# A change to a kernel

A Trainium2 kernel in raw Bass. Each change is traced through the code before it is run; then its result is given, and at the end why.

## The inputs

The reference program's inputs, by name, type and shape:

~~~text
x: float32 [2, 1024, 256]
ctx_1024: float32 [2, 77, 256]
mask_Bx1xS2_bk0: bool [2, 1, 77]
mask_BxSxS2_ik0: int32 [2, 1024, 77]
g_xattn: float32 [2]
g_ffn: float32 [2]
L0_xattn_W_out: float32 [256, 256]
L0_xattn_scale: float32 []
L0_xattn_log_C: float32 []
L0_ffn_router_w: float32 [8, 256]
L0_ffn_w1: float32 [256, 3072]
L0_ffn_w2: float32 [3072, 256]
L1_xattn_W_kv: float32 [256, 512]
L1_xattn_b_kv: float32 [512]
L1_xattn_W_q: float32 [256, 256]
L1_xattn_b_q: float32 [256]
L1_xattn_W_o: float32 [256, 256]
L1_xattn_b_o: float32 [256]
L1_ffn_U1: float32 [256, 64]
L1_ffn_V1: float32 [64, 1024]
L1_ffn_b1: float32 [1024]
L1_ffn_U2: float32 [1024, 64]
L1_ffn_V2: float32 [64, 256]
L1_ffn_b2: float32 [256]
~~~

## The kernel

This version passes the check below. Parts that the changes do not touch are left out, as marked.

~~~python
# ... lines 1 to 4 stand in the diff
F32R = mybir.dt.float32r
BF16 = mybir.dt.bfloat16
I32 = mybir.dt.int32
U8 = mybir.dt.uint8
ALU = mybir.AluOpType
ACT = mybir.ActivationFunctionType
AX = mybir.AxisListType
P = 128
B, S, E = 2, 1024, 256
H, DH = 16, 16
KEYS = 77
G = 2
HG = H // G
PAIRS = HG // 2
KM = P // 2
KL = KEYS - KM
RL = KL * HG
NC = PAIRS + 1
ROWS = KEYS * HG
T = 512
NT = T // P
NB = S // T
BL = B * NB
KE = E // P
WIDTHS = [256] * 4 + [512] * 4
NX = len(WIDTHS)
# ... lines 31 to 35 left out
RANK = 64
# ... lines 37 to 39 left out
EPS = 1e-5
CG = G * NC
SC, DEN, TURN, OUT, PRJ = (0, 1), (2, 3), 4, (5, 6), (7, 3)
# ... lines 43 to 55 stand in the diff
    return (1, 2, 0)[n % 3] if part == LAST else (1, 2, 0, 3)[n % 4]
def output_banks(part, n):
    return (5, 6) if n % 2 == 0 else (7, 3) if part == LAST or (part == FIRST and n < 5) else (4, 7)
# ... lines 59 to 62 left out
def flamingo(nc, x, ctx_rows, ctx_t, mask0, mask1, gates, logc, scale0, w_out_t, router_t, w1, w2, wk, wv, bk, bv,
             wq, bq, wo, bo, u1, v1, b1, u2, v2, b2, consts, out):
    stack = ExitStack()
    with stack:
        def sb(name, shape, dt=F32):
            return stack.enter_context(nc.sbuf_tensor(name, shape, dt))
        def sem(name):
# ... lines 70 to 76 stand in the diff
        minus_half, eps_sb = sb("minus_half", [P, NT]), sb("eps_sb", [P, NT])
        unit_raw = sb("unit_raw", [P, 2, KE + UC, UW])
        unit_h, unit_l = sb("unit_h", [P, 2, KE + UC, UW], F32R), sb("unit_l", [P, 2, KE + UC, UW], F32R)
        rt_raw, rth, rtl = sb("rt_raw", [P, KE, NX]), sb("rth", [P, KE, NX], F32R), sb("rtl", [P, KE, NX], F32R)
        w_out_sb, wo_sb = sb("w_out_sb", [P, KE, E]), sb("wo_sb", [P, KE, E])
        wqh, wql = sb("wqh", [P, KE, E], F32R), sb("wql", [P, KE, E], F32R)
# ... lines 83 to 94 stand in the diff
        ebias = sb("ebias", [P, B, 2])
        mbias = sb("mbias", [P, BL * NT, KEYS], BF16)
        mbT = sb("mbT", [KEYS, B * S], BF16)
        kdh, kdl = sb("kdh", [P, B, G, ROWS], F32R), sb("kdl", [P, B, G, ROWS], F32R)
        vd = sb("vd", [P, 2 * B, 2, E])
        xs = sb("xs", [P, BL * NT, E])
# ... lines 101 to 105 left out
        pr, gl = work[:], work[:, 0:4, :]
        ur, hf = work[:, 0:4, :], work[:, 4:8, :]
        wide = unit_raw[:].rearrange("p s k n -> p (s k n)")
        mask1_sb = wide[:, 0:BL * NT * KEYS].bitcast(I32).rearrange("p (t n) -> p t n", n=KEYS)
        wq_raw = wide[:, 3 * T:4 * T].rearrange("p (k n) -> p k n", k=KE)
        wide = xs[:, 2 * NT:, :].rearrange("p t n -> p (t n)")
        minus_raw, key_raw = wide[0:32, 0:G * ROWS], wide[0:KEYS, G * ROWS:(G + 1) * ROWS]
        v1_raw = work[:, 8:10, :].rearrange("p a n -> p (a n)")
# ... lines 114 to 120 stand in the diff
        hh, hl = (split[:, n].rearrange("p a g n -> p (a g) n") for n in range(2))
        ph, pl = split[:, 0, :, 0], split[:, 1, :, 0]
        mx, mxl, mxs = sb("mx", [P, NT, H]), sb("mxl", [P, NT, H]), sb("mxs", [P, NT, 2, H])
# ... lines 124 to 129 stand in the diff
        def tile_of(banks, t):
            return bank[:, banks[t // 2], (t % 2) * E:(t % 2 + 1) * E]
        gates_loaded, gates_ready = sem("gates_loaded"), sem("gates_ready")
        consts_loaded, context_loaded, weights_loaded = sem("consts_loaded"), sem("context_loaded"), sem("weights_loaded")
        vd_loaded, mask1_loaded = sem("vd_loaded"), sem("mask1_loaded")
        x_loaded = [sem(f"x_loaded{i}") for i in range(BL)]
        cleared, ready, pool_ready = sem("cleared"), sem("ready"), sem("pool_ready")
        keys_split, keys_act = sem("keys_split"), sem("keys_act")
        kd_ready, vd_ready = [sem(f"kd_ready{l}") for l in range(2 * B)], sem("vd_ready")
        carried, carried_pool, chain = sem("carried"), sem("carried_pool"), sem("chain")
        kv_done, kv_copied = sem("kv_done"), sem("kv_copied")
        unit_loaded = [sem("unit_loaded0"), sem("unit_loaded1")]
        unit_high, unit_low = sem("unit_high"), sem("unit_low")
        stat, aggr, vare, rstd_done, xn_done = sem("stat"), sem("aggr"), sem("vare"), sem("rstd_done"), sem("xn_done")
        turned, turned_high, turned_low = sem("turned"), sem("turned_high"), sem("turned_low")
        scored = [sem("scored0"), sem("scored1")]
# ... lines 146 to 151 stand in the diff
        added = [sem("added0"), sem("added1")]
        routed, logits, logits_turned = sem("routed"), sem("logits"), sem("logits_turned")
        odds, comb_ready = sem("odds"), sem("comb_ready")
        hidden, rectified, squared = sem("hidden"), sem("rectified"), sem("squared")
        high, low, down, mixed = sem("high"), sem("low"), sem("down"), sem("mixed")
        q_done, q_high, q_low = sem("q_done"), sem("q_high"), sem("q_low")
        rowscores, rowmax, rowrest, restmax = sem("rowscores"), sem("rowmax"), sem("rowrest"), sem("restmax")
        split_max, max_turned, max_ready = sem("split_max"), sem("max_turned"), sem("max_ready")
        biased = sem("biased")
        low1, low1_high, low1_low = sem("low1"), sem("low1_high"), sem("low1_low")
        inner, gelu_done, low2, low2_copied = sem("inner"), sem("gelu_done"), sem("low2"), sem("low2_copied")
        ffn_done, res_done = sem("ffn_done"), sem("res_done")
        stored = sem("stored")
# ... lines 165 to 197 left out
        def spread_keys(engine, b, l):
            for g in range(G):
                for dst, src in ((kdh, kh), (kdl, kl)):
# ... lines 201 to 206 left out
                    ins = engine.tensor_tensor(dst[:, b, g, PAIRS * P:ROWS].rearrange("p (k h) -> p k h", h=HG),
# ... lines 208 to 211 left out
        def _(sp):
# ... lines 213 to 217 left out
            sp.dma_start(cst[:], consts[:, 0:C_MINUS]).then_inc(consts_loaded, 16)
            for b in range(B):
                sp.dma_start(cT[:, b], ctx_t[b].rearrange("(k p) n -> p k n", p=P)).then_inc(context_loaded, 16)
            sp.dma_start(gate_raw[:], gates.partition_broadcast(P)).then_inc(gates_loaded, 16)
            sp.dma_start(cap[:, 0:1], logc.partition_broadcast(P)).then_inc(gates_loaded, 16)
            sp.dma_start(scale_raw[:], scale0.partition_broadcast(P)).then_inc(gates_loaded, 16)
            sp.wait_ge(cleared, 2)
            for b in range(B):
                for part, (k0, n, heads) in enumerate(((0, KM, 2), (KM, KL, HG))):
                    src = mask0[b, k0:k0 + n].unsqueeze(1).unsqueeze(1).to_broadcast([n, heads, 1])
                    sp.dma_start(mask0_sb[0:n * heads, b, part:part + 1], src).then_inc(context_loaded, 16)
                    src = ctx_rows[b, k0:k0 + n, :].unsqueeze(1).to_broadcast([n, heads, E])
                    sp.dma_start(vd[0:n * heads, b, part, :], src).then_inc(vd_loaded, 16)
            load_x(1)
# ... lines 232 to 238 stand in the diff
            sp.dma_start(rt_raw[:], router_t.rearrange("(k p) n -> p k n", p=P)).then_inc(mask1_loaded, 16)
            sp.dma_start(wq_raw, wq.rearrange("(k p) n -> p k n", p=P)).then_inc(mask1_loaded, 16)
            for half in range(2):
                rs = slice(half * RANK, (half + 1) * RANK)
                sp.dma_start(v1_raw[rs], v1).then_inc(mask1_loaded, 16)
                sp.dma_start(v2_sb[rs, :], v2).then_inc(mask1_loaded, 16)
            for dst, src in ((bq_sb, bq), (b1_sb, b1)):
                sp.dma_start(dst[:], src).then_inc(mask1_loaded, 16)
            for dst, src in ((bo_rows, bo), (b2_rows, b2)):
                sp.dma_start(dst[:], src.partition_broadcast(P)).then_inc(mask1_loaded, 16)
            sp.dma_start(key_raw, consts[0:KEYS, C_KEY:C_END]).then_inc(mask1_loaded, 16)
            for dst, src in ((wo_sb, wo), (u1_sb, u1), (u2_sb, u2)):
                sp.dma_start(dst[:], src.rearrange("(k p) n -> p k n", p=P)).then_inc(mask1_loaded, 16)
            sp.wait_ge(ready, 3)
# ... lines 253 to 272 left out
        def _(pe):
# ... lines 274 to 277 left out
            def turn(s, i, k):
                if (s, i) not in order:
                    return
                pe.wait_ge(xn_done, NT * (norm_at[s, i] + 1))
                n = KE * order[s, i] + k
                if n:
                    pe.wait_ge(turned_low, n)
                if k == 0 and s == 2 and i:
                    pe.wait_ge(*((q_low, G) if i == 1 else (max_ready, i)))
                if k == 0 and s == 3:
                    pe.wait_ge(*((restmax, G * (i + 3) + 1) if i + 3 < BL else (max_ready, BL)))
                for t in range(NT):
                    ins = pe.transpose(bank[:, TURN, t * P:(t + 1) * P],
                                       xn[:, slot[s, i], t, k * P:(k + 1) * P], ident)
                ins.then_inc(turned, 1)
# ... lines 293 to 295 left out
            def scores(a, i, g, c):
                b, r = i // NB, rows_of(c)
                n = CG * i + NC * g + c
                s = bank[0:r, SC[n % 2], :]
                if n >= 2:
                    pe.wait_ge(capped if a == 0 else prob[1], n - 1)
                if a == 1 and i and n % CG == 0:
                    pe.wait_ge(max_ready, i + 1)
                if a == 1 and g == 1 and c < 2 and i + 1 < BL:
                    pe.wait_ge(rowmax, G * NT * (i + 2))
                ks = slice(P * c, P * c + r)
                if a == 0:
                    ins = split3(s, kdh[:, b, g, ks], kdl[:, b, g, ks], xTh[:, i, g, :], xTl[:, i, g, :], True, True)
                else:
                    pe.matmul(s, rows_of_key[:, ks], mbT[:, i * T:(i + 1) * T], start=True, stop=False,
                              skip_group_check=True)
                    split3(s, kdh[:, b, g, ks], kdl[:, b, g, ks], qh[:, i % 2, g, :], ql[:, i % 2, g, :], False, False)
                    ins = pe.matmul(s, minus_head[:, g, ks], mxT[:, i % 2, :], start=False, stop=True,
                                    skip_group_check=True)
                ins.then_inc(scored[a], 1)
            def weigh(a, i, g):
# ... lines 317 to 319 left out
                if i:
                    pe.wait_ge(normed[a], G * (i - 1) + g + 1)
                if i and g:
# ... lines 323 to 342 stand in the diff
                w = w_out_sb if a == 0 else wo_sb
                pe.wait_ge(normed[a], G * (i + 1))
                if i:
                    pe.wait_ge(added[a], NT * i)
                if a == 1:
                    pe.wait_ge(restmax, G * min(i + 3, BL))
                for t in range(NT):
                    for g in range(G):
                        ins = pe.matmul(tile_of(PRJ, t), at[:, g, t * P:(t + 1) * P], w[:, g, :],
                                        start=(g == 0), stop=(g == G - 1))
                    if t % 2:
                        ins.then_inc(projected[a], 1)
            def prepare_keys():
                pe.wait_ge(weights_loaded, 16 * 5)
                for b in range(B):
                    for g in range(G):
                        for k in range(KE):
                            ins = pe.matmul(bank[:, DEN[b], g * 128:g * 128 + KEYS], wk_sb[:, k, g * P:(g + 1) * P],
                                            cT[:, b, k, :], start=(k == 0), stop=(k == KE - 1))
                    ins.then_inc(kv_done, 1)
            def prepare_values(b):
                pe.wait_ge(keys_split, b + 1)
                for part, r in enumerate((P, RL)):
                    for k in range(KE):
                        ins = pe.matmul(bank[0:r, OUT[b], part * E:(part + 1) * E],
# ... lines 368 to 370 left out
            def prepare_mask(b):
                pe.wait_ge(ready, 4)
                pe.wait_ge(kv_copied, 2)
                for t in range(NB * NT):
                    ins = pe.transpose(bank[:, PRJ[b], :].bitcast(BF16)[0:KEYS, t * P:(t + 1) * P],
                                       mbias[:, b * NB * NT + t, :], ident_b[:])
                ins.then_inc(kv_done, 1)
            def attend0():
                for i in range(BL):
# ... lines 380 to 385 left out
                    if i == BL - 1:
                        pe.wait_ge(ready, 9)
                        route(0)
                    scores(0, i, 0, 2)
                    weigh(0, i - 1, 1)
                    if i == 0:
# ... lines 392 to 397 stand in the diff
                    scores(0, i, 1, 0)
                    if i == 0:
                        prepare_values(1)
                    scores(0, i, 1, 1)
                    turn(1, i - 2, 0)
                    scores(0, i, 1, 2)
# ... lines 404 to 415 stand in the diff
            def attend1():
                for i in range(BL):
                    last = i + 1 == BL
                    scores(1, i, 0, 0)
                    scores(1, i, 0, 1)
                    if not last:
                        queries(i + 1, 0)
                    scores(1, i, 0, 2)
                    weigh(1, i - 1, 1)
# ... lines 425 to 430 stand in the diff
                    scores(1, i, 1, 0)
                    turn(3, i - 2, 0)
# ... lines 433 to 443 stand in the diff
            def queries(i, g):
                xT_ready(2, i)
                if g or i:
                    pe.wait_ge(q_low, G * i + g)
                for k in range(KE):
                    gs = slice(g * P, (g + 1) * P)
                    ins = split3(bank[:, TURN, :], wqh[:, k, gs], wql[:, k, gs], xTh[:, i, k, :], xTl[:, i, k, :],
                                 k == 0, k == KE - 1)
                ins.then_inc(q_done, 1)
            def row_scores(i):
# ... lines 454 to 459 left out
                for g in range(G):
# ... lines 461 to 474 left out
                    for t in range(NT):
# ... lines 476 to 478 left out
                        ins = pe.matmul(o, qh[:, i % 2, g, t * P:(t + 1) * P], kdh[:, b, g, PAIRS * P:ROWS],
                                        start=False, stop=True)
                    ins.then_inc(rowrest, 1)
            def turn_max(i):
# ... lines 483 to 485 left out
                for t in range(NT):
                    ins = pe.transpose(bank[0:32, TURN, t * P:(t + 1) * P],
                                       mxs[:, t, :, :].rearrange("p a h -> p (a h)"), ident)
                ins.then_inc(max_turned, 1)
            def first_product(part, n):
                pair, c = divmod(n, UC)
                s, i = ORDER[part][pair % len(ORDER[part])]
                for k in range(KE):
                    ws = slice(c * P, (c + 1) * P)
                    ins = split3(bank[:, hidden_bank(part, n), :], unit_h[:, s, k, ws], unit_l[:, s, k, ws],
                                 xTh[:, i, k, :], xTl[:, i, k, :], k == 0, k == KE - 1)
                ins.then_inc(hidden, 1)
            def route(i):
                xT_ready(1, i if i in (0, BL - 1) else BL - 2)
                if i:
                    pe.wait_ge(odds, i)
                for k in range(KE):
                    ins = split3(bank[0:NX, TURN, :], rth[:, k, :], rtl[:, k, :], xTh[:, i, k, :], xTl[:, i, k, :],
                                 k == 0, k == KE - 1)
                ins.then_inc(routed, 1)
                pe.wait_ge(logits, i + 1)
                for t in range(NT):
                    ins = pe.transpose(bank[:, TURN, t * NX:(t + 1) * NX], lg[0:NX, t * P:(t + 1) * P],
                                       ident[0:NX, 0:NX])
                ins.then_inc(logits_turned, 1)
            def expert_step(v, part, step):
# ... lines 512 to 528 left out
                for t in range(NT):
                    ts = slice(t * P, (t + 1) * P)
                    ins = split3(tile_of(output_banks(part, pair), t), hh[:, n, ts], hl[:, n, ts],
# ... lines 532 to 534 left out
            def low_rank_in(i):
# ... lines 536 to 540 left out
                for k in range(KE):
                    xf = (xTh[:, i, k, :], xTl[:, i, k, :])
                    for m, part in enumerate(xf):
                        ins = pe.matmul(bank[k * RANK:(k + 1) * RANK, DEN[0], :], u1_sb[:, k, :], part.bitcast(F32),
                                        start=(m == 0), stop=(m == 1), skip_group_check=True)
                ins.then_inc(low1, 1)
            def low_rank_out(i):
# ... lines 548 to 554 left out
                for t in range(NT):
                    ins = pe.matmul(tile_of(PRJ, t), qq[:, i % 2, t * P:(t + 1) * P], v2_sb[:], start=True, stop=True)
                    if t % 2:
                        ins.then_inc(ffn_done, 1)
            def low_rank(i):
                for n in range(NF + 2):
# ... lines 561 to 570 left out
                    if n >= 3 and n % 2:
                        pe.wait_ge(gelu_done, NF * i + n - 1)
                        for j in (n - 3, n - 2):
                            rs = slice(RANK * (j % 2), RANK * (j % 2) + RANK)
                            ins = pe.matmul(bank[rs, OUT[i % 2], :], u2_sb[:, j, :], gl[:, j % 4, :],
                                            start=(j < 2), stop=(j >= NF - 2), skip_group_check=True)
                        ins.then_inc(low2, 1)
                    if n == 3:
                        low_rank_out(i - 1)
                    if n == 5:
                        low_rank_in(i + 1)
            pe.wait_ge(consts_loaded, 16)
# ... lines 583 to 600 stand in the diff
                expert_step(0, FIRST, step)
                if step == 3:
                    turn(1, BL - 1, 0)
                elif step == 4:
                    turn(1, BL - 1, 1)
# ... lines 606 to 625 left out
            pe.wait_ge(kd_ready[B], 1)
            pe.wait_ge(kd_ready[B + 1], 1)
            row_scores(0)
            turn_max(0)
            pe.wait_ge(max_ready, 1)
            attend1()
# ... lines 632 to 637 stand in the diff
                low_rank(i)
                if i == 0:
                    turn(3, BL - 1, 0)
                    turn(3, BL - 1, 1)
            low_rank_out(BL - 1)
        @block.scalar
        def _(act):
            def turned_high_copy(s, i, k):
                if (s, i) not in order:
                    return
                n = KE * order[s, i] + k
                act.wait_ge(turned, n + 1)
                nc.scalar.activation(xTh[:, i, k, :], bank[:, TURN, :], ACT.Copy).then_inc(turned_high, 1)
# ... lines 651 to 658 left out
            def exponent(a, i, n):
# ... lines 660 to 665 left out
                if i:
                    act.wait_ge(weighed[a], G * (i - 1) + g + 1)
                if a == 0:
                    act.wait_ge(capped, CG * i + n + 1)
                    part = c // PAIRS
                    nc.scalar.activation(pr[0:r, n, :], th[0:r, n % 2, :], ACT.Exp, scale=cap[0:r, 1:2],
                                         bias=ebias[0:r, i // NB, part:part + 1]).then_inc(prob[0], 1)
                else:
# ... lines 674 to 679 stand in the diff
                                     bias=bq_sb[:, g:g + 1]).then_inc(q_high, 1)
            def copy_max(i):
                act.wait_ge(max_turned, i + 1)
                nc.scalar.activation(mxT[:, i % 2, :], bank[0:32, TURN, :], ACT.Copy).then_inc(max_ready, 1)
            def route_odds(i):
                act.wait_ge(routed, i + 1)
                nc.scalar.activation(lg[0:NX, :], bank[0:NX, TURN, :], ACT.Copy).then_inc(logits, 1)
                act.wait_ge(logits_turned, i + 1)
                nc.scalar.activation(route_sb[:, 0, i * NT:(i + 1) * NT, :].rearrange("p t e -> p (t e)"),
                                     bank[:, TURN, 0:NT * NX], ACT.Exp, scale=-1.0).then_inc(odds, 1)
            def rectify(part, n, at_step):
                act.wait_ge(hidden, at_step)
                nc.scalar.activation(ur[:, n % 4, :], bank[:, hidden_bank(part, n), :], ACT.Relu).then_inc(rectified, 1)
            def hidden_high(part, n, at_step):
                act.wait_ge(squared, at_step)
                if part != FIRST or n >= 4:
                    act.wait_ge(down, at_step - (2 if part == LAST and STEPS <= n < SPAN else 4))
                nc.scalar.activation(hh[:, hidden_slot(part, n), :], hf[:, n % 4, :], ACT.Copy).then_inc(high, 1)
# ... lines 698 to 702 left out
            def low_rank_high(i):
# ... lines 704 to 706 left out
                nc.scalar.activation(ph[:, i % 2, :], bank[:, DEN[0], :], ACT.Copy).then_inc(low1_high, 1)
# ... lines 708 to 712 left out
            nc.scalar.mul(scale_q[:], scale_raw[:], DH ** -0.5).then_inc(gates_ready, 1)
# ... lines 714 to 717 left out
            for i in range(BL):
                for n in range(CG):
                    cap_scores(i, n)
# ... lines 721 to 726 stand in the diff
                        route_odds(0)
# ... lines 728 to 741 stand in the diff
                    turned_high_copy(1, BL - 1, 0)
                elif step == 4:
                    turned_high_copy(1, BL - 1, 1)
# ... lines 745 to 759 left out
            turned_high_copy(2, 1, 0)
            turned_high_copy(2, 1, 1)
            copy_max(0)
            for i in range(BL):
# ... lines 764 to 769 stand in the diff
                        queries_high(i + 1, n - 1)
                    if n == 7 and not last:
                        copy_max(i + 1)
                    if n >= 8:
# ... lines 774 to 781 stand in the diff
                    act.wait_ge(inner, m + 1)
                    if m >= 4:
# ... lines 784 to 854 left out
        def _(dve):
            v = nc.vector
            chained = [0]
            def link(ins):
                chained[0] += 1
                ins.then_inc(chain, 1)
                dve.wait_ge(chain, chained[0])
            def norm(s, i):
# ... lines 863 to 883 left out
                last = [m for m in norms[:n] if slot[m] == slot[s, i]]
                if last:
                    dve.wait_ge(turned, KE * (order[last[-1]] + 1))
                for t in range(NT):
                    v.tensor_scalar(xn[:, slot[s, i], t, :], xs[:, i * NT + t, :], mv[:, t, 0:1], rstd[:, t:t + 1],
                                    ALU.subtract, ALU.mult).then_inc(xn_done, 1)
            def turned_low_part(s, i, k):
                if (s, i) not in order:
                    return
# ... lines 893 to 907 stand in the diff
                if a == 1:
                    dve.wait_ge(biased, bias_at[2, i])
                for t in range(NT):
                    dve.wait_ge(projected[a], NT // 2 * i + t // 2 + 1)
                    row = xs[:, i * NT + t, :]
                    v.scalar_tensor_tensor(out=row, in0=tile_of(PRJ, t), scalar=gate[:, 2 * a:2 * a + 1], in1=row,
                                           op0=ALU.mult, op1=ALU.add).then_inc(added[a], 1)
            def square(part, n, at_step):
                dve.wait_ge(rectified, at_step)
                if part != FIRST or n >= 4:
                    dve.wait_ge(high, at_step - 4)
                    dve.wait_ge(low, at_step - 4)
                v.tensor_tensor(hf[:, n % 4, :], bank[:, hidden_bank(part, n), :], ur[:, n % 4, :],
                                ALU.mult).then_inc(squared, 1)
            def hidden_low(part, n, at_step):
                dve.wait_ge(high, at_step)
                m = hidden_slot(part, n)
                v.tensor_tensor(hl[:, m, :], hf[:, n % 4, :], hh[:, m, :].bitcast(F32), ALU.subtract).then_inc(low, 1)
            def choose(t0, t1):
# ... lines 927 to 930 left out
                m1, k1, m2, k2, den, inv, ginv, _ = (rone[:, i, tiles] for i in range(8))
# ... lines 932 to 980 left out
            def queries_low(i, g):
                dve.wait_ge(q_high, G * i + g + 1)
                v.scalar_tensor_tensor(out=ql[:, i % 2, g, :], in0=bank[:, TURN, :], scalar=bq_sb[:, g:g + 1],
                                       in1=qh[:, i % 2, g, :].bitcast(F32), op0=ALU.add,
                                       op1=ALU.subtract).then_inc(q_low, 1)
# ... lines 986 to 1026 left out
            def layer1_context():
# ... lines 1028 to 1031 left out
                v.tensor_scalar(mbias[:], mask1_sb, 0.0, MASKED, ALU.is_equal, ALU.mult).then_inc(ready, 1)
                for b in range(B):
                    dve.wait_ge(kv_done, b + 1)
                    for g in range(G):
                        link(v.tensor_scalar(k1[:, b, g, :], bank[:, DEN[b], g * 128:g * 128 + KEYS],
                                             bk_sb[:, g:g + 1], None, ALU.add))
                    link(v.tensor_copy(kh[:, B + b], k1[:, b]))
                    v.tensor_tensor(kl[:, B + b], k1[:, b], kh[:, B + b].bitcast(F32),
# ... lines 1040 to 1046 stand in the diff
                        widen(b + 1)
                v.tensor_copy(rth[:], rt_raw[:]).then_inc(ready, 1)
                v.tensor_copy(wqh[:], wq_raw).then_inc(ready, 1)
# ... lines 1050 to 1057 left out
            v.memset(vd[:], 0.0).then_inc(cleared, 1)
            norm(0, 0)
            dve.wait_ge(consts_loaded, 16)
            dve.wait_ge(context_loaded, 16 * 3 * B)
            v.tensor_copy(kh[:, 0:B], cT[:]).then_inc(keys_act, 1)
            dve.wait_ge(keys_act, 1)
            v.tensor_tensor(kl[:, 0:B], cT[:], kh[:, 0:B].bitcast(F32), ALU.subtract).then_inc(keys_act, 1)
# ... lines 1065 to 1069 left out
            link(v.tensor_scalar(ebias[:], mask0_sb[:], REMOVED, cap[:, 2:3], ALU.mult, ALU.add))
            norm(0, 1)
            for i in range(BL):
                turned_low_part(0, i + 1, 0)
# ... lines 1074 to 1101 stand in the diff
            choose(0, AT - NT)
            for step in range(SPAN):
                if step:
                    prepare_hidden(0, FIRST, step)
# ... lines 1106 to 1135 left out
            turned_low_part(2, 1, 0)
            turned_low_part(2, 1, 1)
            row_max(0)
            norm(2, 2)
            for i in range(BL):
# ... lines 1141 to 1160 stand in the diff
            norm(3, BL - 1)
            for i in range(BL):
                result(i - 1)
                low_rank_low(i + 1)
                dve.wait_ge(low2, NF // 2 * (i + 1))
                v.tensor_copy(qq[:, i % 2, :], bank[:, OUT[i % 2], :]).then_inc(low2_copied, 1)
# ... lines 1167 to 1170 left out
def kernel(**inputs):
# ... lines 1172 to 1180 left out
    row = _np.arange(ROWS)
    main = row < PAIRS * P
    key_of_row = _np.where(main, row % P // 2, KM + (row - PAIRS * P) // HG)
    head_of_row = _np.where(main, row // P * 2 + row % 2, (row - PAIRS * P) % HG)
    consts = _np.zeros((P, C_END), _np.float32)
    consts[:, C_EYE:C_SAME2] = _np.eye(P)
# ... lines 1187 to 1193 stand in the diff
    consts[0:KEYS, C_KEY:C_END] = _np.arange(KEYS)[:, None] == key_of_row[None, :]
    named = {
# ... lines 1196 to 1225 left out
    for name, v in named.items():
        v = _np.ascontiguousarray(v)
        arrays[f"in_{name}"] = v
        args.append(nc.dram_tensor(f"in_{name}", v.shape, _mybir.dt.from_np(v.dtype), kind="ExternalInput").ap())
    args.append(nc.dram_tensor("out_0", (B, S, E), F32, kind="ExternalOutput").ap())
# ... lines 1231 to 1233 left out
~~~

## The check

Each version is built for the chip and then run in the instruction-level simulator with its race detector on. The run must end, and the outputs must be finite and agree with the reference within bounds. A version can fail by a data race, a semaphore race, a deadlock, NaN or inf, wrong values, a read of memory that it has not written, or a refusal by the build. The simulator fills memory that was never written with NaN and refuses most reads of bytes that still belong to an earlier tile.

## Change 1, to the kernel above

~~~diff
--- before.py
+++ after.py
@@ -1,4 +1,5 @@
 from contextlib import ExitStack
+import numpy as np
 import concourse.bass as bass
 from concourse import mybir
 F32 = mybir.dt.float32
@@ -43,13 +44,12 @@
 FIRST, MIDDLE, LAST = range(3)
 SPAN = 2 * STEPS
 AHEAD = 3
-ORDER = [[(0, 0), (0, 1), (0, 2), (1, 0), (0, 3), (1, 1), (1, 2), (1, 3)],
+ORDER = [[(0, 0), (0, 1), (1, 0), (0, 2), (0, 3), (1, 1), (1, 2), (1, 3)],
          [(s, i) for s in range(2) for i in range(BL)]]
-ORDER.append(ORDER[FIRST])
+ORDER.append([(0, 0), (0, 1), (0, 2), (1, 0), (0, 3), (1, 1), (1, 2), (1, 3)])
 FREED = UC * (1 + max(n for n, (s, i) in enumerate(ORDER[FIRST]) if s == 0))
-C_EYE, C_SAME2, C_SAME8, C_HEAD, C_RANK, C_MINUS, C_KEY, C_END = (
-    0, P, P + 32, 2 * P + 32, 2 * P + 32 + HG, 2 * P + 32 + 2 * HG, 2 * P + 32 + 2 * HG + G * ROWS,
-    2 * P + 32 + 2 * HG + (G + 1) * ROWS)
+C_EYE, C_SAME2, C_SAME8, C_HEAD, C_RANK, C_SUM2, C_SUM8, C_SPREAD, C_MINUS, C_KEY, C_END = (
+    int(n) for n in np.cumsum([0, P, 32, P, HG, HG, 32 + HG - 2, 32, T, G * ROWS, ROWS]))
 def hidden_bank(part, n):
     if part == FIRST and n < SPAN:
         return n % 3
@@ -70,7 +70,8 @@
             return stack.enter_context(nc.semaphore(name))
         cst = sb("cst", [P, C_MINUS])
         ident, same2, same8 = cst[:, 0:P], cst[:, C_SAME2:C_SAME8], cst[:, C_SAME8:C_HEAD]
-        head_of_feature, rank_of_expert = cst[:, C_HEAD:C_RANK], cst[:, C_RANK:C_MINUS]
+        head_of_feature, rank_of_expert = cst[:, C_HEAD:C_RANK], cst[:, C_RANK:C_SUM2]
+        sum2, sum8, spread_head = cst[:, C_SUM2:C_SUM8], cst[:, C_SUM8:C_SPREAD], cst[:, C_SPREAD:C_MINUS]
         minus_head = sb("minus_head", [32, G, ROWS], F32R)
         rows_of_key = sb("rows_of_key", [KEYS, ROWS], BF16)
         ident_b = sb("ident_b", [P, P], BF16)
@@ -83,12 +84,11 @@
         u1_sb, u2_sb, v2_sb = sb("u1_sb", [P, KE, RANK]), sb("u2_sb", [P, NF, RANK]), sb("v2_sb", [P, E])
         v1h, v1l = sb("v1h", [P, NF * P], F32R), sb("v1l", [P, NF * P], F32R)
         bk_sb, bq_sb, b1_sb = sb("bk_sb", [P, G]), sb("bq_sb", [P, G]), sb("b1_sb", [P, NF])
-        bv_rows, bo_rows, b2_rows = sb("bv_rows", [P, E]), sb("bo_rows", [P, E]), sb("b2_rows", [P, E])
+        bo_rows, b2_rows = sb("bo_rows", [P, E]), sb("b2_rows", [P, E])
         gate_raw, gate = sb("gate_raw", [P, 4]), sb("gate", [P, 4])
         cap, scale_raw, scale_q = sb("cap", [P, 3]), sb("scale_raw", [P, 1]), sb("scale_q", [P, 1])
         cT = sb("cT", [P, B, KE, KEYS])
         kh, kl = sb("kh", [P, 2 * B, G, KEYS], F32R), sb("kl", [P, 2 * B, G, KEYS], F32R)
-        k1 = sb("k1", [P, B, G, KEYS])
         ctx_wide_flat = sb("ctx_wide", [P, T])
         ctx_wide = ctx_wide_flat[:, 0:KE * (P + RL)].rearrange("p (k n) -> p k n", k=KE)
         mask0_sb = sb("mask0_sb", [P, B, 2], U8)
@@ -114,7 +114,7 @@
         th = sb("th", [P, 2, T])
         qq = th
         lg = ctx_wide_flat
-        at = sb("at", [P, G, T])
+        at, inv_sb = sb("at", [P, G, T]), sb("inv_sb", [P, P])
         wk_sb, wv_sb = (xn[:, 1, g * KE:(g + 1) * KE, :] for g in range(G))
         split = sb("split", [P, 2, 2, G, T], F32R)
         qh, ql = split[:, 0], split[:, 1]
@@ -124,6 +124,9 @@
         mxT = sb("mxT", [32, 2, T], F32R)
         AT = BL * NT
         route_sb = sb("route_sb", [P, 6, AT, NX])
+        early = route_sb[:].rearrange("p a t n -> p (a t n)")
+        bv_rows = early[:, 0:E]
+        k1 = early[:, E:E + B * G * KEYS].rearrange("p (b g n) -> p b g n", b=B, g=G)
         rone = sb("rone", [P, 8, AT])
         comb, comb_now = sb("comb", [P, UNITS, AT]), sb("comb_now", [P, 2, AT])
         bank = stack.enter_context(nc.psum_tensor("bank", [P, 8, 512], F32))
@@ -146,6 +149,8 @@
         capped = sem("capped")
         prob = [sem("prob0"), sem("prob1")]
         weighed = [sem("weighed0"), sem("weighed1")]
+        spreaded = [sem("spreaded0"), sem("spreaded1")]
+        weighed_copied = [sem("weighed_copied0"), sem("weighed_copied1")]
         inverse = [sem("inverse0"), sem("inverse1")]
         normed = [sem("normed0"), sem("normed1")]
         projected = [sem("projected0"), sem("projected1")]
@@ -232,7 +237,7 @@
             for dst, src in ((wk_sb, wk), (wv_sb, wv)):
                 sp.dma_start(dst, src.rearrange("(k p) n -> p k n", p=P)).then_inc(weights_loaded, 16)
             sp.dma_start(bk_sb[:], bk).then_inc(weights_loaded, 16)
-            sp.dma_start(bv_rows[:], bv.partition_broadcast(P)).then_inc(weights_loaded, 16)
+            sp.dma_start(bv_rows, bv.partition_broadcast(P)).then_inc(weights_loaded, 16)
             sp.dma_start(w_out_sb[:], w_out_t.rearrange("(k p) n -> p k n", p=P)).then_inc(weights_loaded, 16)
             sp.dma_start(mask1_sb, mask1.rearrange("b (t p) n -> p (b t) n", p=P)).then_inc(mask1_loaded, 16)
             sp.dma_start(minus_raw, consts[0:32, C_MINUS:C_KEY]).then_inc(mask1_loaded, 16)
@@ -323,20 +328,31 @@
                     pe.wait_ge(added[a], NT * i)
                 if (i, g) == (0, 0):
                     pe.wait_ge(vd_ready, 4 * (a + 1))
-                for v in (True, False):
-                    o = bank[:, (OUT if v else DEN)[g], :]
-                    if v:
-                        pe.wait_ge(prob[a], CG * i + NC * g + PAIRS)
-                    for c in range(PAIRS):
-                        ps = slice(32 * c, 32 * c + 32)
-                        w = vd[:, B * a + b, 0, g * P + 32 * c:g * P + 32 * c + 32] if v else same2
-                        pe.matmul(o[ps], w, pr[:, NC * g + c, :], start=True, stop=False, skip_group_check=True)
+                pe.wait_ge(prob[a], CG * i + NC * g + PAIRS)
+                for c in range(PAIRS):
+                    ps = slice(32 * c, 32 * c + 32)
+                    pe.matmul(bank[ps, OUT[g], :], vd[:, B * a + b, 0, g * P + 32 * c:g * P + 32 * c + 32],
+                              pr[:, NC * g + c, :], start=True, stop=False, skip_group_check=True)
+                for c in range(PAIRS):
+                    for t in range(NT):
+                        pe.matmul(bank[32 * t:32 * t + 32, DEN[g], 0:P], sum2[:, HG - 2 - 2 * c:HG - 2 - 2 * c + 32],
+                                  pr[:, NC * g + c, t * P:(t + 1) * P], start=(c == 0), stop=False,
+                                  skip_group_check=True)
                 pe.wait_ge(prob[a], CG * i + NC * (g + 1))
-                for v in (True, False):
-                    w = vd[0:RL, B * a + b, 1, g * P:(g + 1) * P] if v else same8[0:RL]
-                    ins = pe.matmul(bank[:, (OUT if v else DEN)[g], :], w, pr[0:RL, NC * g + PAIRS, :],
-                                    start=False, stop=True, skip_group_check=True)
-                ins.then_inc(weighed[a], 1)
+                for t in range(NT):
+                    pe.matmul(bank[32 * t:32 * t + 32, DEN[g], 0:P], sum8[0:RL],
+                              pr[0:RL, NC * g + PAIRS, t * P:(t + 1) * P], start=False, stop=True,
+                              skip_group_check=True)
+                pe.matmul(bank[:, OUT[g], :], vd[0:RL, B * a + b, 1, g * P:(g + 1) * P], pr[0:RL, NC * g + PAIRS, :],
+                          start=False, stop=True, skip_group_check=True).then_inc(weighed[a], 1)
+            def spread(a, i, g):
+                if i < 0:
+                    return
+                pe.wait_ge(inverse[a], G * i + g + 1)
+                for t in range(NT):
+                    ins = pe.matmul(bank[:, DEN[g], t * P:(t + 1) * P], spread_head[:, t * P:(t + 1) * P], inv_sb[:],
+                                    start=True, stop=True)
+                ins.then_inc(spreaded[a], 1)
             def project(a, i):
                 if i < 0:
                     return
@@ -392,6 +408,7 @@
                         prepare_keys()
                     scores(0, i, 0, 3)
                     turn(0, i + 1, 1)
+                    spread(0, i - 1, 1)
                     scores(0, i, 0, 4)
                     if i == 0:
                         prepare_values(0)
@@ -404,12 +421,13 @@
                     turn(1, i - 2, 1)
                     if i == 0:
                         pe.wait_ge(kv_copied, 4)
+                    project(0, i - 1)
                     weigh(0, i, 0)
                     if i == 0:
                         for b in range(B):
                             prepare_mask(b)
                     scores(0, i, 1, 3)
-                    project(0, i - 1)
+                    spread(0, i, 0)
                     scores(0, i, 1, 4)
                     if i == 0:
                         pe.wait_ge(kv_copied, 6)
@@ -425,6 +443,7 @@
                     if not last:
                         queries(i + 1, 1)
                     scores(1, i, 0, 3)
+                    spread(1, i - 1, 1)
                     scores(1, i, 0, 4)
                     if not last:
                         row_scores(i + 1)
@@ -433,11 +452,12 @@
                     scores(1, i, 1, 1)
                     scores(1, i, 1, 2)
                     turn(3, i - 2, 1)
+                    project(1, i - 1)
                     weigh(1, i, 0)
                     if not last:
                         turn_max(i + 1)
-                    project(1, i - 1)
                     scores(1, i, 1, 3)
+                    spread(1, i, 0)
                     turn(2, i + 2, 0)
                     scores(1, i, 1, 4)
                     turn(2, i + 2, 1)
@@ -583,18 +603,19 @@
             turn(0, 0, 0)
             turn(0, 0, 1)
             attend0()
-            turn(1, BL - 2, 0)
             pe.wait_ge(unit_low, 1)
             pe.wait_ge(prob[0], CG * BL - 1)
             first_product(FIRST, 0)
-            turn(1, BL - 2, 1)
             weigh(0, BL - 1, 1)
-            route(1)
             first_product(FIRST, 1)
-            route(2)
+            spread(0, BL - 1, 1)
             pe.wait_ge(normed[0], G * BL - 1)
             first_product(FIRST, 2)
             project(0, BL - 1)
+            turn(1, BL - 2, 0)
+            turn(1, BL - 2, 1)
+            route(1)
+            route(2)
             for step in range(SPAN):
                 if step == UC:
                     pe.wait_ge(added[0], NT * BL)
@@ -632,6 +653,7 @@
             turn(3, BL - 2, 0)
             turn(3, BL - 2, 1)
             weigh(1, BL - 1, 1)
+            spread(1, BL - 1, 1)
             low_rank_in(0)
             project(1, BL - 1)
             for i in range(BL):
@@ -674,6 +696,13 @@
                     act.wait_ge(scored[1], CG * i + n + 1)
                     nc.scalar.activation(pr[0:r, n, :], bank[0:r, SC[n % 2], :], ACT.Exp,
                                          scale=DH ** -0.5).then_inc(prob[1], 1)
+            def copy_weighed(a, i, g):
+                if i < 0:
+                    return
+                act.wait_ge(weighed[a], G * i + g + 1)
+                if i:
+                    act.wait_ge(projected[a], NT // 2 * i)
+                nc.scalar.activation(at[:, g, :], bank[:, OUT[g], :], ACT.Copy).then_inc(weighed_copied[a], 1)
             def queries_high(i, g):
                 act.wait_ge(q_done, G * i + g + 1)
                 nc.scalar.activation(qh[:, i % 2, g, :], bank[:, TURN, :], ACT.Identity,
@@ -721,6 +750,10 @@
                     if (i, n) == (0, 9):
                         act.wait_ge(ready, 10)
                     exponent(0, i, n - 1)
+                    if n == 3:
+                        copy_weighed(0, i - 1, 1)
+                    if n == 8:
+                        copy_weighed(0, i, 0)
                     if n in (2, 4):
                         turned_high_copy(0, i + 1, n // 2 - 1)
                     if (i, n) == (BL - 1, 1):
@@ -728,14 +761,15 @@
                     if n in (7, 8):
                         turned_high_copy(1, i - 2, n - 7)
             exponent(0, BL - 1, CG - 1)
-            turned_high_copy(1, BL - 2, 0)
             act.wait_ge(weighed[0], G * BL - 1)
             rectify(FIRST, 0, 1)
+            copy_weighed(0, BL - 1, 1)
+            rectify(FIRST, 1, 2)
+            hidden_high(FIRST, 0, 1)
+            turned_high_copy(1, BL - 2, 0)
             turned_high_copy(1, BL - 2, 1)
             route_odds(1)
-            rectify(FIRST, 1, 2)
             route_odds(2)
-            hidden_high(FIRST, 0, 1)
             for step in range(SPAN):
                 expert_step(0, FIRST, step)
                 if step == 3:
@@ -764,6 +798,10 @@
                 last = i + 1 == BL
                 for n in range(CG):
                     exponent(1, i, n)
+                    if n == 3:
+                        copy_weighed(1, i - 1, 1)
+                    if n == 8:
+                        copy_weighed(1, i, 0)
                     if n in (5, 6):
                         turned_high_copy(3, i - 2, n - 5)
                     if n in (1, 2) and not last:
@@ -774,8 +812,8 @@
                         turned_high_copy(2, i + 2, n - 8)
             turned_high_copy(3, BL - 2, 0)
             turned_high_copy(3, BL - 2, 1)
+            copy_weighed(1, BL - 1, 1)
             low_rank_high(0)
-            act.wait_ge(weighed[1], G * BL)
             for i in range(BL):
                 for n in range(NF):
                     m = NF * i + n
@@ -893,15 +931,19 @@
                 dve.wait_ge(turned_high, KE * order[s, i] + k + 1)
                 v.tensor_tensor(xTl[:, i, k, :], bank[:, TURN, :], xTh[:, i, k, :].bitcast(F32),
                                 ALU.subtract).then_inc(turned_low, 1)
+            def invert(a, i, g):
+                if i < 0:
+                    return
+                dve.wait_ge(weighed[a], G * i + g + 1)
+                if a or i or g:
+                    dve.wait_ge(*((spreaded[a], G * i + g) if i or g else (spreaded[0], G * BL)))
+                v.reciprocal(inv_sb[:], bank[:, DEN[g], 0:P]).then_inc(inverse[a], 1)
             def normalise(a, i, g):
                 if i < 0:
                     return
-                dve.wait_ge(weighed[a], G * i + g + 1)
-                if i:
-                    dve.wait_ge(projected[a], NT // 2 * i)
-                v.reciprocal(at[:, g, :], bank[:, DEN[g], :]).then_inc(inverse[a], 1)
-                dve.wait_ge(inverse[a], G * i + g + 1)
-                v.tensor_tensor(at[:, g, :], bank[:, OUT[g], :], at[:, g, :], ALU.mult).then_inc(normed[a], 1)
+                dve.wait_ge(spreaded[a], G * i + g + 1)
+                dve.wait_ge(weighed_copied[a], G * i + g + 1)
+                v.tensor_tensor(at[:, g, :], at[:, g, :], bank[:, DEN[g], :], ALU.mult).then_inc(normed[a], 1)
             def add(a, i):
                 if i < 0:
                     return
@@ -1040,7 +1082,7 @@
                                     ALU.subtract).then_inc(kv_copied, 1)
                 for b in range(B):
                     dve.wait_ge(kv_done, B + b + 1)
-                    link(v.tensor_tensor(vd[:, B + b, 0, :], bank[:, OUT[b], 0:E], bv_rows[:], ALU.add))
+                    link(v.tensor_tensor(vd[:, B + b, 0, :], bank[:, OUT[b], 0:E], bv_rows, ALU.add))
                     v.tensor_tensor(vd[0:RL, B + b, 1, :], bank[0:RL, OUT[b], E:2 * E], bv_rows[0:RL],
                                     ALU.add).then_inc(kv_copied, 1)
                     if b + 1 < B:
@@ -1074,28 +1116,31 @@
                 if i == 0:
                     dve.wait_ge(weights_loaded, 16 * 5)
                     widen(0)
+                invert(0, i - 1, 1)
+                turned_low_part(0, i + 1, 1)
                 normalise(0, i - 1, 1)
-                turned_low_part(0, i + 1, 1)
                 if i == 0:
                     layer1_context()
                 norm(0, i + 2)
                 turned_low_part(1, i - 2, 0)
                 turned_low_part(1, i - 2, 1)
+                add(0, i - 1)
+                invert(0, i, 0)
                 normalise(0, i, 0)
                 if i == 0:
                     for b in range(B):
                         dve.wait_ge(kv_done, 2 * B + b + 1)
                         v.tensor_copy(mbT[:, b * S:(b + 1) * S],
                                       bank[0:KEYS, PRJ[b], :].bitcast(BF16)).then_inc(kv_copied, 1)
-                add(0, i - 1)
                 norm(1, i - 1)
+            invert(0, BL - 1, 1)
+            square(FIRST, 0, 1)
+            normalise(0, BL - 1, 1)
+            dve.sem_inc(mixed, 2 * NT)
+            square(FIRST, 1, 2)
+            hidden_low(FIRST, 0, 1)
             turned_low_part(1, BL - 2, 0)
             turned_low_part(1, BL - 2, 1)
-            normalise(0, BL - 1, 1)
-            dve.sem_inc(mixed, 2 * NT)
-            square(FIRST, 0, 1)
-            square(FIRST, 1, 2)
-            hidden_low(FIRST, 0, 1)
             prepare_hidden(0, FIRST, 0)
             add(0, BL - 1)
             norm(1, BL - 1)
@@ -1141,20 +1186,24 @@
                 last = i + 1 == BL
                 if not last:
                     queries_low(i + 1, 0)
+                invert(1, i - 1, 1)
+                if not last:
+                    queries_low(i + 1, 1)
                 normalise(1, i - 1, 1)
                 if not last:
-                    queries_low(i + 1, 1)
                     row_max(i + 1)
                 turned_low_part(3, i - 2, 0)
                 turned_low_part(3, i - 2, 1)
+                add(1, i - 1)
+                invert(1, i, 0)
                 normalise(1, i, 0)
                 turned_low_part(2, i + 2, 0)
-                add(1, i - 1)
                 turned_low_part(2, i + 2, 1)
                 norm(3, i - 1)
                 norm(2, i + 3)
             turned_low_part(3, BL - 2, 0)
             turned_low_part(3, BL - 2, 1)
+            invert(1, BL - 1, 1)
             normalise(1, BL - 1, 1)
             low_rank_low(0)
             add(1, BL - 1)
@@ -1187,7 +1236,11 @@
     consts[:, C_SAME2:C_SAME8] = (r[:, None] % 2) == (_np.arange(32)[None, :] // DH)
     consts[:, C_SAME8:C_HEAD] = (r[:, None] % HG) == (r[None, :] // DH)
     consts[:, C_HEAD:C_RANK] = (r[:, None] // DH) == _np.arange(HG)[None, :]
-    consts[:, C_RANK:C_MINUS] = NX - _np.arange(NX)
+    consts[:, C_RANK:C_SUM2] = NX - _np.arange(NX)
+    consts[:, C_SUM2:C_SUM8] = (_np.arange(32 + HG - 2)[None, :] + 2 - r[:, None] % 2) % HG == 0
+    consts[:, C_SUM8:C_SPREAD] = (_np.arange(32)[None, :] % HG) == (r[:, None] % HG)
+    for t in range(NT):
+        consts[:, C_SPREAD + t * P:C_SPREAD + (t + 1) * P] = r[:, None] == 32 * t + r[None, :] // DH
     for g in range(G):
         consts[0:32, C_MINUS + g * ROWS:C_MINUS + (g + 1) * ROWS] = \
             -((_np.arange(32)[:, None] % H) == (g * HG + head_of_row[None, :])).astype(_np.float32)
~~~

### Trace

1. Hunks in order.
 - Header: imports numpy, reorders ORDER[FIRST], spells out ORDER[LAST], rebuilds the C_ constants.
 - Buffers: `cst` views `sum2`, `sum8`, `spread_head`; `bv_rows` and `k1` become views of `route_sb`; new `inv_sb`.
 - Semaphores: `spreaded`, `weighed_copied`, two each. The `bv_rows` DMA target changes.
 - PE: `weigh` puts compact sums in DEN[g] columns 0:128; new `spread`; `project` moves ahead of `weigh(…,0)`; the tail of layer 0 is reordered; a last `spread(1, BL-1, 1)` is added.
 - ACT: `copy_weighed` calls; tail reordered; `act.wait_ge(weighed[1], G * BL)` removed.
 - DVE: `invert` split from `normalise`; `add` earlier; tail reordered.
 - Host: the SUM2, SUM8 and SPREAD constants are filled.

2. Constants. The cumsum has 11 entries for 11 names: 0, 128, 160, 288, 296, 304, 342, 374, 886, 2118, 2734. C_RANK is 8 wide and NX is 8. `sum2` is 38 wide; the slice `HG - 2 - 2 * c` starts at 6, 4, 2, 0 and ends at most at 38. Column j of the slice is one when (j - 2c - r%2) % 8 == 0, so j%8 = 2c + r%2, which agrees with `row // P * 2 + row % 2`. `sum8` gives j%8 = r%8, the head of the rest rows. `spread_head` picks row 32t + m//16 for output feature m. The algebra agrees, and rows 8 to 31 of each block are copies of positive sums, so the reciprocal stays finite.

3. Does `start=(c == 0)` erase another group? Each t writes one quadrant, partitions 32t to 32t+31, of bank DEN[g]. The PSUM page of the Trainium skill says a start clears bank × written quadrants, so the four groups are independent. All 128 partitions × 128 columns are written before `v.reciprocal(inv_sb[:], bank[:, DEN[g], 0:P])`. In `spread`, four full-height starts hit one bank, but each is a single matmul into its own columns; only bits are cleared, nothing accumulates later. Operands are fp32 from SBUF, and `normalise` has one PSUM input.

4. Who orders `inv_sb` and DEN? `invert(a,i,g)` waits `weighed` G*i+g+1, then `spreaded` G*i+g: the previous reader is done. For layer 1's first trip it waits `spreaded[0]` 8. `spread` waits `inverse`, so its overwrite of DEN follows the read. The next `weigh` waits `normed[a], G * (i - 1) + g + 1`. The increment of `weighed` sits on the last OUT matmul, after the DEN ones; the TensorE page states matmuls complete in program order. Closed.

5. `at` and OUT. `copy_weighed` writes `at[:, g]` after `projected` 2i, meaning project(i-1) has read it. For i=1, g=0 it needs 2, and project(0,0) now precedes weigh(0,1,0), so the wait can be met. `normalise` waits `weighed_copied`, so `normed` also covers ACT's read of OUT. PRJ[1] is bank 3 = DEN[1]: project waits `normed` G*(i+1), and weigh with g=1 waits `added` NT*i. Closed.

6. Can attend0 lock? Middle trip i=2: PE scores(0,3), turn(0,3,1), spread(0,1,1), scores(0,4). DVE runs turned_low(0,3,0), invert(0,1,1), then turned_low(0,3,1). The last needs ACT at n=4, hence scores(0,4), hence spread, hence only invert, which is earlier. Later, ACT n=8 needs scores(1,3); PE reaches that after turn(1,0,1), project(0,1) and weigh(0,2,0), none of which needs ACT's k=1 copy. That copy then lets DVE reach add(0,1), invert(0,2,0), and PE spread(0,2,0). At i=0, mask transposes precede spread(0,0,0), and the mbT copies follow normalise; `kv_copied` 6 is waited after scores(0,0,1,4). No cycle.

7. Can attend1 lock? PE: queries(i+1,1), scores(0,3), spread(1,i-1,1), row_scores(i+1). DVE: queries_low 0, invert, queries_low 1, normalise, row_max. ACT's copy at n=3 needs only scores(0,3). project(1,i-1) waits `restmax` from row_max, which precedes the turned_low(3) parts. spread(1,i,0) waits invert after add(1,i-1), fed by that project; turn(2,i+2,0) comes after. At i=3 every i+1 part drops out. The banks of row_scores are mostly left out, but it stays after weigh on PE. Closed as far as printed.

8. Layer 0 tail. PE: product 0, weigh(3,1), product 1, spread(3,1), `normed` 7, product 2, project, turns, route 1, route 2. Product 2 writes bank 2 = DEN[0], last read by normalise(0,3,0), the 7th `normed`. ACT: rectify 0, copy_weighed, rectify 1, hidden_high 0, turned copies, odds. DVE: invert, square 0, normalise, square 1, hidden_low 0, turned_low. Each waits on an earlier peer only. `square(FIRST, 1, 2)` writes work slot 5, a g=1 slot of `pr`; invert before it has waited `weighed` 8. Does turn(1,3,0) at step 3 overwrite TURN before odds 2 is read? hidden_high 1 onward follows route_odds(2) on ACT, and three expert steps consume those results; the expert_step waits themselves are left out.

9. Removed wait before the gelu writes into `gl`, which shares `pr`. `copy_weighed(1, BL - 1, 1)` waits `weighed[1]` 2*3+1+1 = 8 = G*BL, just before low_rank_high. The guard survives. low_rank_in(0) writes bank 2 after spread(1,3,1), which waits inverse 8; DVE issues that after normalise(1,3,0), in its strict FIFO. Closed.

10. Aliases. `early` has 6*16*8 = 768 words; 256 + 308 = 564 are used. The DMA is counted in `weights_loaded` 80, waited by DVE before use. The first printed later writer is route_odds(0) at i=3; PE has passed `kv_copied` 4, the last bv_rows use, before `routed`. Closed.

11. ORDER. (1,0) moves from index 3 to 2; (0,3) stays at 4, so FREED is unchanged, and each token block still sees s=0 before s=1. The unit-1 readiness waits sit in left-out lines that appear to take their position from ORDER. SBUF changes by 2328 + 512 - 1024 - 1232 = +584 B; the total cannot be formed.

12. Forecast: no fault follows from the printed lines. The riskiest new access is `spread` overwriting the DEN sums that `invert` reads, closed by `pe.wait_ge(inverse[a], G * i + g + 1)`. What remains open is the unprinted unit waits after the reorder and the space total. A pass is expected.

Verdict before the run: it passes the check (chance of passing: 80 in 100).

### Result

The version passed the check.

## Why change 1 passed

A near version failed with a data race:

~~~text
PsumBankConflict: PSUM bank conflict (core 0): PE WRITE(bank) and the earlier PE WRITE(bank) both use PSUM bank 2, partitions 0-31, and nothing orders them: the earlier instruction is PE instruction #101 and engine PE is only synchronized with PE instructions through #81. PSUM collision: two Tensor Engine matmuls from different row tiles (stationary operands at SBUF partitions 0 and 32, tiling mode 32x128) write the same PSUM bank quadrant (partitions 0-127 and 0-127) without ordering. The PE array runs different row tiles of one tiling mode concurrently; on trn2 this is NRT error 1004 (PSUM_COLLISION) at 4 or more fp32 columns per matmul and silently wrong sums at 1-2 columns.
[cut]
~~~

From that version to this one (the hunks that bear on the fault; 11 others are left out):

~~~diff
--- before.py
+++ after.py
@@ -49,6 +49,6 @@
 ORDER.append([(0, 0), (0, 1), (0, 2), (1, 0), (0, 3), (1, 1), (1, 2), (1, 3)])
 FREED = UC * (1 + max(n for n, (s, i) in enumerate(ORDER[FIRST]) if s == 0))
-C_EYE, C_SAME2, C_SAME8, C_HEAD, C_RANK, C_SUM2, C_SUM8, C_MINUS, C_KEY, C_END = (
-    int(n) for n in np.cumsum([0, P, 32, P, HG, HG, 32 + HG - 2, 32, G * ROWS, ROWS]))
+C_EYE, C_SAME2, C_SAME8, C_HEAD, C_RANK, C_SUM2, C_SUM8, C_SPREAD, C_MINUS, C_KEY, C_END = (
+    int(n) for n in np.cumsum([0, P, 32, P, HG, HG, 32 + HG - 2, 32, T, G * ROWS, ROWS]))
 def hidden_bank(part, n):
     if part == FIRST and n < SPAN:
@@ -72,5 +72,5 @@
         ident, same2, same8 = cst[:, 0:P], cst[:, C_SAME2:C_SAME8], cst[:, C_SAME8:C_HEAD]
         head_of_feature, rank_of_expert = cst[:, C_HEAD:C_RANK], cst[:, C_RANK:C_SUM2]
-        sum2, sum8 = cst[:, C_SUM2:C_SUM8], cst[:, C_SUM8:C_MINUS]
+        sum2, sum8, spread_head = cst[:, C_SUM2:C_SUM8], cst[:, C_SUM8:C_SPREAD], cst[:, C_SPREAD:C_MINUS]
         minus_head = sb("minus_head", [32, G, ROWS], F32R)
         rows_of_key = sb("rows_of_key", [KEYS, ROWS], BF16)
@@ -349,6 +351,6 @@
                 pe.wait_ge(inverse[a], G * i + g + 1)
                 for t in range(NT):
-                    ins = pe.matmul(bank[:, DEN[g], t * P:(t + 1) * P], same8[32 * t:32 * t + HG, :],
-                                    inv_sb[32 * t:32 * t + HG, :], start=True, stop=True)
+                    ins = pe.matmul(bank[:, DEN[g], t * P:(t + 1) * P], spread_head[:, t * P:(t + 1) * P], inv_sb[:],
+                                    start=True, stop=True)
                 ins.then_inc(spreaded[a], 1)
             def project(a, i):
@@ -1237,5 +1239,7 @@
     consts[:, C_RANK:C_SUM2] = NX - _np.arange(NX)
     consts[:, C_SUM2:C_SUM8] = (_np.arange(32 + HG - 2)[None, :] + 2 - r[:, None] % 2) % HG == 0
-    consts[:, C_SUM8:C_MINUS] = (_np.arange(32)[None, :] % HG) == (r[:, None] % HG)
+    consts[:, C_SUM8:C_SPREAD] = (_np.arange(32)[None, :] % HG) == (r[:, None] % HG)
+    for t in range(NT):
+        consts[:, C_SPREAD + t * P:C_SPREAD + (t + 1) * P] = r[:, None] == 32 * t + r[None, :] // DH
     for g in range(G):
         consts[0:32, C_MINUS + g * ROWS:C_MINUS + (g + 1) * ROWS] = \
~~~

The easiest place to break is `spread`. Four matmuls issue back to back with no wait between them, and each writes all 128 partitions of `bank[:, DEN[g], t * P:(t + 1) * P]`, one bank, in four column blocks.

The near version used `same8[32 * t:32 * t + HG, :]` with `inv_sb[32 * t:32 * t + HG, :]`. Those operands are 8 partitions starting at 32t, so the four matmuls occupy four row tiles. The message reports two of them: stationary operands at SBUF partitions 0 and 32, tiling mode 32x128, both writing bank 2. Bank 2 is `DEN[0]`, so the pair is likely t=0 and t=1 of a g=0 `spread`.

The rule comes from the message and from the Trainium skill's PSUM page: different row tiles of one tiling mode may not write one bank's quadrant at once, and software must order them. Disjoint columns do not help.

The passing line reads `spread_head[:, t * P:(t + 1) * P], inv_sb[:]`, contracting over all 128 partitions, so every matmul spans all the rows. The row choice moves into the constants, `r[:, None] == 32 * t + r[None, :] // DH`; the other rows meet zeros. That needs finite values in every row of `inv_sb`, which the 32-wide `sum2` and `sum8` slices supply. In `weigh` the four sums take different quadrants, which may share a bank.

On a chip. No chip run of this version is shown, and a pass in the simulator leaves that open.

The trace in hindsight. Steps 2 and 3 carried the most weight: the selector algebra, the finite values in all 32 rows of each block, and `start` per bank × quadrant. Step 4's `inverse` and `spreaded` waits order `inv_sb` and the sums.

The decisive hazard was not tested. Step 3 says "four full-height starts hit one bank" and weighs only cleared bits; it does not ask which row tiles the operands occupy, so the line that prevents the near version's failure went unnamed.

Steps 7, 8 and 11 rested partly on left-out lines: the banks of `row_scores`, the waits in `expert_step`, the unit loading and the space total. Step 9 rested on DVE issue order; the waits at the head of `low_rank_in` are left out. The pass settles these for the simulator and the build only.

To carry over. When several unordered matmuls write one PSUM bank, check the start partition and height of the stationary and moving operands, and the tiling mode: short slices at 32t make separate row tiles that, in one tiling mode, collide in a shared bank and quadrant, even in disjoint columns.
